# A change to a kernel

A Trainium2 kernel in raw Bass. Each change is traced through the code before it is run; then its result is given, and at the end why.

## The inputs

From the reference program:

~~~python
kernel_name = 'mk_seq_postln_d2_jaxref_r8_2af678'
~~~

The reference program's inputs, by name, type and shape:

~~~text
L0_attn_u: float32 [8, 256, 256]
L0_attn_Wq: float32 [256, 256]
L0_attn_bq: float32 [256]
L0_attn_Wk: float32 [256, 256]
L0_attn_bk: float32 [256]
L0_attn_Wv: float32 [256, 256]
L0_attn_bv: float32 [256]
L0_attn_convq_w: float32 [256, 1, 3]
L0_attn_convq_b: float32 [256]
L0_attn_convk_w: float32 [256, 1, 3]
L0_attn_convk_b: float32 [256]
L0_attn_ssm_kernel: float32 [256, 256]
L0_attn_D_skip: float32 [256]
L0_attn_Wo: float32 [256, 256]
L0_attn_bo: float32 [256]
L0_ffn_ln1_w: float32 [256]
L0_ffn_ln2_w: float32 [256]
L0_ffn_Wq: float32 [256, 256]
L0_ffn_Wk: float32 [256, 256]
L0_ffn_Wv: float32 [256, 256]
L0_ffn_Wo: float32 [256, 256]
L0_ffn_A: float32 [256, 16]
L0_ffn_B: float32 [16, 1024]
L0_ffn_W_in_base: float32 [1024, 256]
L0_ffn_W_up_base: float32 [1024, 256]
L0_ffn_W_down: float32 [256, 1024]
L1_attn_Wq: float32 [256, 256]
L1_attn_Wk: float32 [256, 256]
L1_attn_Wv: float32 [256, 256]
L1_attn_Wo: float32 [256, 256]
L1_ffn_gate_w: float32 [64, 256]
L1_ffn_experts_w1: float32 [64, 176, 256]
L1_ffn_experts_w2: float32 [64, 256, 176]
L1_ffn_shared_gate_up: float32 [704, 256]
L1_ffn_shared_down: float32 [256, 352]
~~~

## The kernel

This version passes the check below. Parts that the changes do not touch are left out, as marked.

~~~python
from contextlib import ExitStack
import numpy as np
import concourse.bass as bass
from concourse import mybir
P = 128
NB, L, D = 8, 256, 256
KT = D // P
TT = L // P
NT = NB * TT
HEADS, HD = 16, 16
PAIR = 2 * HD
GROUPS = P // PAIR
F_MLP = 1024
FT = F_MLP // P
R_MOD = 16
MOD_SCALE = 0.1
E_N, I_N, TOPK = 64, 176, 6
IH = I_N // 2
SH_I = 2 * I_N
SH_TILES = [(0, 128), (128, 128), (256, SH_I - 256)]
PAIRS = NB * L * TOPK
CHUNKS = E_N + (PAIRS - E_N) // P
CAP = P + NB * L
X_ROWS = (E_N + 1) * CAP
# ... lines 25 to 30 stand in the diff
RSQRT_MAGIC = 0x5F3759DF
ROUND = 8388608.0
F32, BF16 = mybir.dt.float32, mybir.dt.bfloat16
I32, U32 = mybir.dt.int32, mybir.dt.uint32
ALU = mybir.AluOpType
ACT = mybir.ActivationFunctionType
AX = mybir.AxisListType.X
VEC = {"bq": 0, "bk": 2, "bv": 4, "cqb": 6, "ckb": 8, "skip": 10, "ln1": 12, "ln2": 14, "cqw": 16, "ckw": 22}
VEC_N = 28
CST = {"ident": 0, "iota": 128, "region": 192, "even": 256, "odd": 257, "chunk": 258}
CST_N = 260
CSB = {"ident": 0, "ones": 128, "before": 256, "mask0": 384, "mask1": 896}
CSB_N = 1408
def constants():
# ... lines 45 to 71 left out
    fwd = np.concatenate([re, im_packed, im[:, :P], re_nyq], 1)
    fwd = fwd.reshape(KT, P, 6 * P).transpose(1, 0, 2)
# ... lines 74 to 77 left out
    inv = np.concatenate([ire, iim], 0).reshape(2 * FREQ_TILES, P, L).transpose(1, 0, 2)
    return {
        "cst": c, "csb": b.astype(mybir.dt.np(BF16)),
        "fwd": np.ascontiguousarray(fwd, np.float32), "inv": np.ascontiguousarray(inv, np.float32),
    }
def build(nc, d):
    x_rows = nc.dram_tensor("x_rows", (X_ROWS, D), F32, kind="Internal").ap()
    y_rows = nc.dram_tensor("y_rows", (CHUNKS * P, D), F32, kind="Internal").ap()
    with ExitStack() as ctx:
        def sb(name, shape, dt=F32):
            return ctx.enter_context(nc.sbuf_tensor(name, shape, dt))
# ... lines 89 to 91 left out
        cst, csb = sb("cst", [P, CST_N]), sb("csb", [P, CSB_N], BF16)
        ident, iota, region = cst[:, 0:128], cst[:, 128:192], cst[:, 192:256]
        even, odd, chunk_no = cst[:, 256:257], cst[:, 257:258], cst[:, 258:260]
        identb, onesb, beforeb = csb[:, 0:128], csb[:, 128:256], csb[:, 256:384]
        mask0, mask1 = csb[:, 384:896], csb[:, 896:1408]
        vec = sb("vec", [P, VEC_N])
        fwd, inv = sb("fwd", [P, KT, 6 * P]), sb("inv", [P, 2 * FREQ_TILES, L])
        ssm = sb("ssm", [P, KT, D])
        a_w = {n: sb(f"a_w{n}", [P, KT, D]) for n in "qkvo"}
        bo = sb("bo", [P, D])
        b_w = {n: sb(f"b_w{n}", [P, KT, D]) for n in "qkv"}
        b_wo = sb("b_wo", [P, KT, D])
        b_a, b_b = sb("b_a", [P, KT, R_MOD]), sb("b_b", [R_MOD, F_MLP])
        w_in, w_up = sb("w_in", [P, KT, F_MLP]), sb("w_up", [P, KT, F_MLP])
        w_down = sb("w_down", [P, FT, D])
        d_w = {n: sb(f"d_w{n}", [P, KT, D]) for n in "qkvo"}
        gate_w = sb("gate_w", [P, KT, E_N])
        sh_gu = sb("sh_gu", [P, KT, 2 * SH_I])
        sh_dn = sb("sh_dn", [P, len(SH_TILES), D])
        X = sb("X", [P, NT, D])
        TOPW = sb("TOPW", [P, NT, TOPK])
        TOPI = sb("TOPI", [P, NT, 8])
        DEST = sb("DEST", [P, NT, TOPK])
        uT = sb("uT", [P, KT, L])
# ... lines 116 to 119 left out
        products = sb("products", [P, 4, FREQ_TILES, D])
        pr = [products[:, n] for n in range(4)]
# ... lines 122 to 127 left out
        for s, r in (("A", qc), ("B", att), ("D", d_kv), ("R", None)):
            nrm[s] = dict(r=r, st=sb(f"st{s}", [P, TT, 6]), mv=sb(f"mv{s}", [P, TT, 2]), v=sb(f"v{s}", [P, TT]),
                          y=sb(f"y{s}", [P, TT]), var=f"n_var{s}", inv=f"n_inv{s}")
        newton = {n: sb(f"newton_{n}", [P, TT], I32 if n == "i" else F32) for n in "it"}
# ... lines 132 to 145 left out
        actT = sb("actT", [P, FT, L])
# ... lines 147 to 155 left out
        pos, hit = sb("pos", [P, TT, E_N]), sb("hit", [P, TT, TOPK, E_N])
        destf, desti = sb("destf", [P, TT, TOPK]), sb("desti", [P, TT * TOPK], I32)
        sgt, sgs, sact = sb("sgt", [P, L]), sb("sgs", [P, L]), sb("sact", [P, len(SH_TILES), L])
        zeros = sb("zeros", [P, D])
        spare = sb("spare", [P, 2])
        cn, cum, before_e = sb("cn", [P, E_N]), sb("cum", [P, E_N]), sb("before_e", [P, E_N])
        shift_e, pad_e = sb("shift_e", [P, E_N]), sb("pad_e", [P, E_N])
# ... lines 163 to 169 stand in the diff
                    at, t[1] = t[1], t[1] + a * b
                    return t[0][0:rows, at:at + a * b].rearrange("p (a b) -> p a b", a=a)
        def ring(n, *shape):
            return [again(*shape) for _ in range(n)]
# ... lines 174 to 187 stand in the diff
            "d_xT d_xT_out d_q d_k_ps d_v d_k_out d_kv d_vh d_o d_r d_x3 d_x3T d_x3T_out d_lg d_max d_ex d_mask "
# ... lines 189 to 195 stand in the diff
            eng.wait_ge(S[name], value)
        def first(b):
            return isinstance(b, int) and b == 0
        def alone(eng):
            if eng.engine == nc.vector.engine:
                eng.memset(spare[:, 0:1], 0.0)
            else:
                eng.tensor_tensor(spare[:, 1:2], ones_row[:, 0:1], ones_row[:, 1:2], ALU.mult).then_inc(S["p_spare"], 1)
        class Chain:
            def __init__(self, eng, name, per):
                self.eng, self.name, self.per, self.k, self.b = eng, name, per, 0, 0
            def start(self, b):
                self.b, self.k = b, 0
            def step(self, ins):
                self.k += 1
                ins.then_inc(S[self.name], 1)
            def wait(self):
                self.eng.wait_ge(S[self.name], self.b * self.per + self.k)
# ... lines 214 to 226 stand in the diff
                    if name in parts:
                        parts[name](b)
            for it in range(3):
                turn(it)
# ... lines 231 to 237 stand in the diff
            def slot(self, n):
                return self.off % n
            def before(self, n):
                return self.i * (RING // n) + self.off // n
        def chunk_loop(eng, skewed, each=None):
            def step(i, off):
                for lag, work in enumerate(skewed):
                    c = Chunk(i, off - lag)
                    if not isinstance(c.no, int) or 0 <= c.no < CHUNKS:
# ... lines 247 to 251 left out
            assert HEAD + turns_in_all * RING == CHUNKS and NT < turns_in_all
            for off in range(HEAD):
                step(0, off)
            if each:
                with eng.Fori(0, NT) as i:
                    body(i)
                    each(i)
                with eng.Fori(NT, turns_in_all) as i:
                    body(i)
            else:
                with eng.Fori(0, turns_in_all) as i:
# ... lines 263 to 266 left out
            if u < GROUPS:
                return [(u, eh, par) for eh in range(KT) for par in range(2)]
            return [((u - GROUPS) // KT, (u - GROUPS) % KT, par) for par in range(2)]
        block = ctx.enter_context(nc.Block())
        def psum(n, a=0, b=512):
            return bank[:, n, a:b]
        def psum3(n):
# ... lines 274 to 304 stand in the diff
            def load(c):
                at = slice(2 * c.no, 2 * c.no + 2) if isinstance(c.no, int) else bass.ds(c.no * 2, 2)
                e, row = nc.values_load_multi_w_load_instructions(table[0:1, at], engines=(sp.engine,), min_val=0,
                                                                  max_val=X_ROWS - P, skip_runtime_bounds_check_because=why)[1]
                e = nc.s_assert_within(e, 0, E_N - 1, skip_runtime_bounds_check_because=why)
                s = c.slot(RING)
                need(sp, "m_xT", c.no - (RING - 1))
                sp.dma_start(xc[s], x_rows[bass.ds(row, P), :].rearrange("p (a b) -> p a b", a=KT)).then_inc(S[f"m_x{s}"], 16)
                need(sp, "m_h", c.no - (RING - 1))
                sp.dma_start(w1[s], d["e_w1"][bass.ds(e, 1)].rearrange("o p k i -> p (o k) i")).then_inc(S[f"m_w{s}"], 16)
                need(sp, "m_y", c.no - (RING - 1))
                sp.dma_start(w2[s], d["e_w2"][bass.ds(e, 1)].rearrange("o p k h -> p (o k) h")).then_inc(S[f"m_w{s}"], 16)
            chunk_loop(sp, [load])
        @block.gpsimd
        def _(pool):
# ... lines 320 to 325 left out
            pool.memset(zeros[:], 0.0).then_inc(S["set_pool"], 1)
            pool.wait_ge(S["ld_u"], 32)
            pool.tensor_tensor(X[:], X[:], bo[:].rearrange("p (o n) -> p o n", o=1).broadcast_to([P, NT, D]),
                               ALU.add).then_inc(S["ub"], 1)
            def A3(b):
                need(pool, "a_pr", b + 1)
                pool.tensor_tensor(Yre, pr[0], pr[1], ALU.subtract)
                pool.tensor_tensor(Yim, pr[2], pr[3], ALU.add).then_inc(S["a_Y"], 1)
            def inverse_root(which):
                m = nrm[which]
                def part(b):
                    need(pool, m["var"], b + 1)
                    pool.tensor_tensor(m["y"][:], m["v"][:], minus_half[:], ALU.pow).then_inc(S[m["inv"]], 1)
                return part
            def D6(b):
                need(pool, "p_spare", b)
                if first(b):
                    pool.wait_ge(S["r_fill"], 16)
                need(pool, "d_dest", b + 1)
                alone(pool)
                for tt in range(TT):
                    for k in range(TOPK):
                        n = tt * TOPK + k
                        pool.indirect_dma_start(x_rows, bass.IndirectOffsetOnAxis(ap=desti[:, n:n + 1].bitcast(U32), axis=0),
# ... lines 350 to 359 stand in the diff
                                            bass.IndirectOffsetOnAxis(ap=rowi[s][:, k:k + 1].bitcast(U32), axis=0)
# ... lines 361 to 371 stand in the diff
                for eh in range(KT):
                    for kt in range(KT):
                        mm = pe.matmul(out[:, eh * L:(eh + 1) * L], w[:, kt, eh * P:(eh + 1) * P], x[:, kt, :],
                                       start=(kt == 0), stop=(kt == KT - 1))
                return mm
            def by_token(out, x, w):
                for tt in range(TT):
                    for kt in range(KT):
                        mm = pe.matmul(out[:, tt * D:(tt + 1) * D], x[:, kt, tt * P:(tt + 1) * P], w[:, kt, :],
                                       start=(kt == 0), stop=(kt == KT - 1))
                return mm
            def turn_tiles(out, x):
                for a in range(2):
                    for b in range(2):
                        t = pe.transpose(out[:, b * 256 + a * P:b * 256 + (a + 1) * P], x[:, a, b * P:(b + 1) * P], ident)
                return t
# ... lines 388 to 394 stand in the diff
                need(pe, "a_r", b)
                project(psum(5), a_w["k"], uT).then_inc(S["a_k"], 1)
                need(pe, "a_q_out", b + 1)
# ... lines 398 to 403 stand in the diff
                            for kt in range(KT):
                                mm = pe.matmul(psum(n, ft * D, (ft + 1) * D), fwd[:, kt, m * P:(m + 1) * P], ssm[:, kt, :],
                                               start=(kt == 0), stop=(kt == KT - 1))
                        mm.then_inc(S["set_pe"], 1)
                need(pe, "a_kv", b + 1)
                need(pe, "a_k_out", b + 1)
                turn_tiles(psum(5), kv).then_inc(S["a_kvT"], 1)
            def A3(b):
                need(pe, "a_kvT_out", b + 1)
                need(pe, "a_v_out", b + 1)
                for n in range(4):
                    for kt in range(KT):
                        mm = pe.matmul(psum(4 + n // 2, (n % 2) * D, (n % 2 + 1) * D), fwd[:, kt, n * P:(n + 1) * P],
                                       kvT[:, kt, :], start=(kt == 0), stop=(kt == KT - 1))
                mm.then_inc(S["a_X"], 1)
            def A4(b):
                need(pe, "a_Y", b + 1)
                for dh in range(KT):
                    for n in range(2 * FREQ_TILES):
                        y = Yre if n < FREQ_TILES else Yim
                        mm = pe.matmul(psum(4, dh * L, (dh + 1) * L), y[:, n % FREQ_TILES, dh * P:(dh + 1) * P],
                                       inv[:, n, :], start=(n == 0), stop=(n == 2 * FREQ_TILES - 1))
                mm.then_inc(S["a_y"], 1)
            def A5(b):
                need(pe, "a_zq", b + 1)
# ... lines 429 to 435 stand in the diff
                                           b_a[:, kt, :], start=(kt == 0), stop=(kt == KT - 1))
                    mm.then_inc(S["set_woa"], 1)
                    pe.wait_ge(S["set_dve"], 2)
                need(pe, "b_xn", b + 1)
                need(pe, "b_act", b * FT)
                turn_tiles(psum(0), xn).then_inc(S["b_hT"], 1)
            def B2(b):
                need(pe, "b_h1", b + 1)
                need(pe, "b_r", b)
                project(psum(1), b_w["q"], h1T).then_inc(S["b_q"], 1)
                project(psum(2), b_w["k"], h1T).then_inc(S["b_k"], 1)
                by_token(psum(3), h1T, b_w["v"]).then_inc(S["b_v"], 1)
            def scores(b, u):
# ... lines 449 to 456 left out
                for h, (g, eh, par) in enumerate(unit_heads(u)):
                    rows = slice(PAIR * g, PAIR * (g + 1))
                    if u < GROUPS:
                        out, qs, ks = psum(n, h * P, (h + 1) * P), slice(0, P), slice(0, P)
                    else:
                        out, qs, ks = psum(n, h * L, (h + 1) * L), slice(P, L), slice(0, L)
                    mm = pe.matmul(out, qm[par][rows, eh, qs], kT[rows, eh, ks], start=False, stop=True,
# ... lines 464 to 499 left out
            def B6a(b):
                need(pe, "b_att", b * 2 + 2)
                turn_tiles(psum(0), att).then_inc(S["b_attT"], 1)
            def B6b(b):
                for kt in range(KT):
                    pe.matmul(bank[0:R_MOD, 1, L:2 * L], b_a[:, kt, :], h2T[:, kt, :], start=(kt == 0), stop=(kt == KT - 1))
                need(pe, "b_attT_out", b + 1)
                for kt in range(KT):
                    mm = pe.matmul(bank[0:R_MOD, 1, 0:L], woa[:, kt, :], attT[:, kt, :], start=(kt == 0), stop=(kt == KT - 1))
# ... lines 509 to 514 stand in the diff
                        need(pe, "b_act", b * FT + f - 2)
                    for kt in range(KT):
                        pe.matmul(psum(n, L, 2 * L), w_up[:, kt, cols], h2T[:, kt, :], start=(kt == 0), stop=(kt == KT - 1))
                    for kt in range(KT):
                        pe.matmul(psum(n, 0, L), w_in[:, kt, cols], h2T[:, kt, :], start=(kt == 0), stop=False)
                    if f == 0:
                        need(pe, "b_mh", b + 1)
                    pe.matmul(psum(n, 0, L), b_b[:, cols], mh[:], start=False, stop=True).then_inc(S["b_gu"], 1)
                return part
            def B8(b):
                for tt in range(TT):
                    for f in range(FT):
                        if tt == 0:
                            need(pe, "b_act", b * FT + f + 1)
                        mm = pe.matmul(psum(1, tt * D, (tt + 1) * D), actT[:, f, tt * P:(tt + 1) * P], w_down[:, f, :],
                                       start=(f == 0), stop=(f == FT - 1))
                mm.then_inc(S["b_dn"], 1)
            def D1(b):
# ... lines 533 to 535 left out
            def D2(b):
                if first(b):
                    pe.wait_ge(S["ld_d"], 128)
# ... lines 539 to 544 left out
            def D3(b):
                need(pe, "d_vh", b + 1)
                by_token(psum(6), vh, d_w["o"]).then_inc(S["d_o"], 1)
            def D4(b):
                need(pe, "d_x3", b + 1)
                turn_tiles(psum(7), x3).then_inc(S["d_x3T"], 1)
            def D4l(b):
# ... lines 552 to 558 left out
            def shared(n):
                at, w = SH_TILES[n]
                def part(b):
                    need(pe, "d_sact", b * 3 + n if n else 0)
                    for g in range(2):
                        for kt in range(KT):
                            mm = pe.matmul(bank[0:w, 7, g * L:(g + 1) * L], sh_gu[:, kt, g * SH_I + at:g * SH_I + at + w],
# ... lines 566 to 568 left out
            def D5(b):
# ... lines 570 to 575 left out
            def SD(b):
# ... lines 577 to 582 left out
            turns(pe, {"A1": A1, "A2": A2, "A3": A3, "A4": A4, "A5": A5, "B1": B1, "B2": B2, "B6a": B6a, "B6b": B6b, "B8": B8,
                       "D1": D1, "D2": D2, "D3": D3, "D4": D4, "D4l": D4l, "D5": D5, "SD": SD,
                       **{f"u{u}": unit(u) for u in range(UNITS + 2)}, **{f"f{f}": mlp(f) for f in range(FT)},
                       **{f"S{n}": shared(n) for n in range(3)}})
            pe.wait_ge(S["d_pos"], NB)
            pe.wait_ge(S["d_base"], NB)
            pe.wait_ge(S["d_dest"], NB)
# ... lines 590 to 612 left out
            def outer(c):
                s, n = c.slot(RING), c.slot(3)
                need(pe, "m_hs", c.no + 1)
                need(pe, "m_y_out", c.no - 1)
                for m in range(2):
                    mm = pe.matmul(psum(6 + c.slot(2), 0, D), hs[n][:, m, :], w2[s][:, m, :], start=(m == 0), stop=(m == 1))
                mm.then_inc(S["m_y"], 1)
# ... lines 620 to 631 stand in the diff
                    need(act, f"a_{n}", b + 1)
                    need(act, used, b)
                    for eh in range(KT):
                        i = act.activation(dst[:, eh, at:at + L], psum(bk, eh * L, (eh + 1) * L), ACT.Identity,
                                           bias=column("b" + n, eh))
                    i.then_inc(S[f"a_{n}_out"], 1)
            def A2(b):
# ... lines 639 to 641 left out
            def B1(b):
# ... lines 643 to 651 left out
            def B2(b):
# ... lines 653 to 675 left out
            def B6a(b):
# ... lines 677 to 679 left out
            def B6b(b):
# ... lines 681 to 689 left out
            def D1(b):
# ... lines 691 to 693 left out
            def D2(b):
# ... lines 695 to 697 left out
            def D4(b):
# ... lines 699 to 701 left out
            def D4m(b):
# ... lines 703 to 713 left out
            turns(act, {"A1": A1, "A2": A2, "B1": B1, "B2": B2, "B6a": B6a, "B6b": B6b, "D1": D1, "D2": D2, "D4": D4, "D4m": D4m,
# ... lines 715 to 719 left out
                need(act, "m_y", c.no - 2)
                act.activation(hs[n], bank[0:IH, 3 + n, 0:2 * P].rearrange("p (a b) -> p a b", a=2), ACT.Silu
                               ).then_inc(S["m_hs"], 1)
            def store(c):
                n = c.slot(3)
                need(act, "m_y_out", c.no + 1)
                rows = slice(c.no * P, (c.no + 1) * P) if isinstance(c.no, int) else bass.ds(c.no * P, P)
# ... lines 727 to 741 stand in the diff
            def col(name, kt, n=1, j=0):
                at = VEC[name] + kt * n + j
                return vec[:, at:at + 1]
            def moments(ch, m, n=TT):
                for t in range(n):
                    i = dve.bn_stats(m["st"][:, t, :], m["r"][:, t, :])
                ch.link(i)
                alone(dve)
                for t in range(n):
                    i = dve.bn_aggr(m["mv"][:, t, :], m["st"][:, t, :])
                ch.link(i)
                return dve.tensor_scalar(m["v"][:, 0:n], m["mv"][:, 0:n, 1], LN_EPS, None, ALU.add)
            def scaled(m, outs):
                for t, out in enumerate(outs):
                    i = dve.tensor_scalar(out, m["r"][:, t, :], m["mv"][:, t, 0:1], m["y"][:, t:t + 1], ALU.subtract, ALU.mult)
                return i
            def rsqrt(ch, m, n):
                v, y, i, t = (a[:, 0:n] for a in (m["v"], m["y"], newton["i"], newton["t"]))
                ch.link(dve.tensor_scalar(i, v.bitcast(I32), 1, None, ALU.logical_shift_right))
                ch.link(dve.tensor_scalar(y.bitcast(I32), i, -1.0, float(RSQRT_MAGIC), ALU.mult, ALU.add))
                for _ in range(3):
                    ch.link(dve.tensor_tensor(t, y, y, ALU.mult))
                    ch.link(dve.tensor_tensor(t, t, v, ALU.mult))
                    ch.link(dve.tensor_scalar(t, t, -0.5, 1.5, ALU.mult, ALU.add))
                    ch.link(dve.tensor_tensor(y, y, t, ALU.mult))
            def slot(b, tt):
                n = b * TT + tt
# ... lines 769 to 775 stand in the diff
                    if n == "q":
                        ca.start(b)
                        need(dve, "a_x1", b)
                    need(dve, f"a_{n}_out", b + 1)
                    for eh in range(KT):
                        i = dve.tensor_scalar(dst[:, eh, :], src[:, eh, 2:2 + L], col(f"c{n}w", eh, 3, 2), col(f"c{n}b", eh),
                                              ALU.mult, ALU.add)
                    ca.link(i)
                    for j in (1, 0):
                        for eh in range(KT):
                            i = dve.scalar_tensor_tensor(dst[:, eh, :], src[:, eh, j:j + L], col(f"c{n}w", eh, 3, j),
                                                         dst[:, eh, :], ALU.mult, ALU.add)
# ... lines 788 to 790 left out
                    if n == "k":
# ... lines 792 to 794 left out
                        dve.tensor_tensor(kv[:], kc[:], v_sb[:], ALU.mult).then_inc(S["a_kv"], 1)
                return part
            def A3(b):
                if first(b):
                    dve.wait_ge(S["set_pe"], 3)
                    for n, t in enumerate((tabA, tabB, tabD)):
                        i = dve.tensor_copy(t[:], psum3(n))
                    i.then_inc(S["set_dve"], 1)
                    dve.wait_ge(S["set_dve"], 1)
                need(dve, "a_X", b + 1)
                need(dve, "a_y", b)
                for n, (bk, tab) in enumerate(((4, tabA), (5, tabB), (4, tabB), (5, tabD))):
                    i = dve.tensor_tensor(pr[n], psum3(bk), tab[:], ALU.mult)
                i.then_inc(S["a_pr"], 1)
            def A4(b):
                need(dve, "a_y", b + 1)
                need(dve, "a_kv", b + 1)
                for eh in range(KT):
                    i = dve.scalar_tensor_tensor(kv[:, eh, :], kv[:, eh, :], col("skip", eh), psum(4, eh * L, (eh + 1) * L),
                                                 ALU.mult, ALU.add)
# ... lines 815 to 818 left out
                dve.tensor_tensor(z[:], kv[:], qc[:], ALU.mult).then_inc(S["a_zq"], 1)
            def A5(b):
                need(dve, "a_o", b + 1)
                if first(b):
                    dve.wait_ge(S["ub"], 1)
                m = nrm["A"]
                dve.tensor_tensor(m["r"][:], psum3(5), slots(X, b), ALU.add).then_inc(S["a_r"], 1)
                need(dve, "a_r", b + 1)
                moments(ca, m).then_inc(S["n_varA"], 1)
            def A5o(b):
                need(dve, "n_invA", b + 1)
                scaled(nrm["A"], [slot(b, tt) for tt in range(TT)]).then_inc(S["a_x1"], 1)
            def A6(b):
# ... lines 832 to 834 left out
                for tt in range(TT):
                    i = dve.scalar_tensor_tensor(xn[:, tt, :], slot(b, tt), 1.0 / D, slot(b, tt), ALU.mult, ALU.mult,
                                                 accum_out=ms[:, tt:tt + 1])
                ca.link(i)
                dve.tensor_scalar(nrm["R"]["v"][:], ms[:], RMS_EPS, None, ALU.add).then_inc(S["n_varR"], 1)
            def A6o(b):
                need(dve, "n_invR", b + 1)
                for tt in range(TT):
                    i = dve.tensor_scalar(xn[:, tt, :], slot(b, tt), nrm["R"]["y"][:, tt:tt + 1], None, ALU.mult)
                i.then_inc(S["b_xn"], 1)
            def B1(b):
                cbn.start(b)
                if first(b):
                    dve.wait_ge(S["set_woa"], 1)
                    dve.tensor_copy(woa[:], psum(1, 0, KT * R_MOD).rearrange("p (k r) -> p k r", k=KT)).then_inc(S["set_dve"], 1)
            def B2(b):
                need(dve, "b_q", b + 1)
                need(dve, "b_s", b * UNITS)
                for par, keep in enumerate((even, odd)):
                    i = dve.tensor_scalar(qm[par][:], psum3(1), keep, None, ALU.mult)
# ... lines 855 to 863 left out
            def divide(tt):
                def part(b):
# ... lines 866 to 869 left out
                    dve.tensor_tensor(att[:, tt, :].rearrange("p (h e) -> p h e", h=HEADS), o[:, :, 0:HD],
                                      rec[:, tt, :].rearrange("p (h o) -> p h o", o=1).broadcast_to([P, HEADS, HD]),
                                      ALU.mult).then_inc(S["b_att"], 1)
                return part
            def B6(b):
                need(dve, "b_tanh", b + 1)
                need(dve, "b_gu", b * FT)
                dve.scalar_tensor_tensor(mh[:], th[:], MOD_SCALE, bank[0:R_MOD, 1, L:2 * L], ALU.mult, ALU.mult
                                         ).then_inc(S["b_mh"], 1)
            def mlp(f):
                def part(b):
# ... lines 881 to 884 left out
                    cbn.link(dve.scalar_tensor_tensor(gs[:, f % 2, :], gt[:, f % 2, :], 1.0, psum(n, 0, L), ALU.add, ALU.mult))
                    dve.scalar_tensor_tensor(actT[:, f, :], gs[:, f % 2, :], 0.5, psum(n, L, 2 * L), ALU.mult, ALU.mult
                                             ).then_inc(S["b_act"], 1)
                return part
            def B8(b):
                need(dve, "b_dn", b + 1)
                m = nrm["B"]
                for tt in range(TT):
                    i = dve.scalar_tensor_tensor(m["r"][:, tt, :], slot(b, tt), 2.0, psum(1, tt * D, (tt + 1) * D), ALU.mult, ALU.add)
                i.then_inc(S["b_r"], 1)
                need(dve, "b_r", b + 1)
                moments(cbn, m).then_inc(S["n_varB"], 1)
                need(dve, "n_invB", b + 1)
                need(dve, "d_r", b)
                need(dve, "d_xT", b)
                scaled(m, [x2[:, tt, :] for tt in range(TT)]).then_inc(S["b_x2"], 1)
            def D2(b):
# ... lines 902 to 905 left out
                dve.tensor_tensor(d_kv[:], d_k[:], psum3(6), ALU.mult).then_inc(S["d_kv"], 1)
                need(dve, "d_kv", b + 1)
                for eh in range(KT):
                    i = dve.tensor_tensor_scan(d_cs[:, eh, :], ones_row[:], d_kv[:, eh, :], 0.0, ALU.mult, ALU.add)
# ... lines 910 to 912 left out
                dve.tensor_tensor(vh[:], psum3(7), d_cs[:], ALU.mult).then_inc(S["d_vh"], 1)
            def D3(b):
# ... lines 915 to 917 left out
                dve.tensor_tensor(m["r"][:], psum3(6), x2[:], ALU.add).then_inc(S["d_r"], 1)
                need(dve, "d_r", b + 1)
                moments(cd, m).then_inc(S["n_varD"], 1)
            def D3o(b):
                need(dve, "n_invD", b + 1)
                need(dve, "d_scat", b * 16 * TT * TOPK)
                need(dve, "d_base", b)
                scaled(nrm["D"], [x3[:, tt, :] for tt in range(TT)]).then_inc(S["d_x3"], 1)
            def D4m(b):
# ... lines 927 to 931 left out
                dve.tensor_scalar(nlg[:], lg8[:, :, 0], -1.0, None, ALU.mult).then_inc(S["d_max"], 1)
            def D4t(b):
# ... lines 934 to 943 left out
            def D4k(b):
                for k in range(TOPK):
                    for tt in range(TT):
                        if k == 0:
                            i = dve.tensor_scalar(mk[:, tt, :], iota, idxf[:, tt, 0:1], None, ALU.is_equal)
                        else:
                            dst = mkb if k == TOPK - 1 else mk
                            i = dve.scalar_tensor_tensor(dst[:, tt, :], iota, idxf[:, tt, k:k + 1], mk[:, tt, :], ALU.is_equal, ALU.add)
                    if k < TOPK - 1:
                        cd.link(i)
                i.then_inc(S["d_mask"], 1)
            def D4w(b):
                cd.link(dve.tensor_reduce(wsum[:], top8[:, :, 0:TOPK], AX, ALU.add))
                cd.link(dve.reciprocal(wrec[:], wsum[:]))
                cd.step(dve.tensor_tensor(slots(TOPW, b), top8[:, :, 0:TOPK],
                                          wrec[:].rearrange("p (t o) -> p t o", o=1).broadcast_to([P, TT, TOPK]), ALU.mult))
                cd.link(dve.tensor_copy(slots(TOPI, b), idxf[:]))
            def shared(n):
                w = SH_TILES[n][1]
                def part(b):
                    need(dve, "d_sgt", b * 3 + n + 1)
                    cd.link(dve.scalar_tensor_tensor(sgs[0:w, :], sgt[0:w, :], 1.0, bank[0:w, 7, 0:L], ALU.add, ALU.mult))
                    if n == 0:
                        need(dve, "d_sd", b)
                    dve.scalar_tensor_tensor(sact[0:w, n, :], sgs[0:w, :], 0.5, bank[0:w, 7, L:2 * L], ALU.mult, ALU.mult
                                             ).then_inc(S["d_sact"], 1)
                return part
            def D5p(b):
                need(dve, "d_rank", b + 1)
                for tt in range(TT):
                    i = dve.tensor_tensor(pos[:, tt, :], psum(6, 128 + tt * E_N, 192 + tt * E_N), region, ALU.add)
                i.then_inc(S["d_pos"], 1)
                for tt in range(TT):
                    cd.link(dve.tensor_tensor(seen[:], seen[:], mkb[:, tt, :], ALU.add))
            def D5h(b):
                need(dve, "d_pos", b + 1)
                for tt in range(TT):
                    for k in range(TOPK):
                        i = dve.scalar_tensor_tensor(hit[:, tt, k, :], iota, idxf[:, tt, k:k + 1], pos[:, tt, :], ALU.is_equal, ALU.mult)
                cd.link(i)
                cd.link(dve.tensor_reduce(destf[:], hit[:], AX, ALU.add))
                need(dve, "d_scat", b * 16 * TT * TOPK)
                cd.step(dve.tensor_copy(slots(DEST, b), destf[:]))
                dve.tensor_copy(desti[:].rearrange("p (t k) -> p t k", t=TT), destf[:]).then_inc(S["d_dest"], 1)
            def SD(b):
                need(dve, "d_sd", b + 1)
                for tt in range(TT):
                    i = dve.tensor_tensor(slot(b, tt), psum(7, tt * D, (tt + 1) * D), x3[:, tt, :], ALU.add)
                i.then_inc(S["d_base"], 1)
            turns(dve, {"A1q": conv("q", q_sb, qc), "A1k": conv("k", k_sb, kc), "A3p": A3, "A4z": A4, "A5n": A5, "A5o": A5o,
                        "A6n": A6, "A6o": A6o, "B1": B1, "B2": B2, **{f"u{u}": unit(u) for u in range(UNITS)},
                        "t0": divide(0), "t1": divide(1), "B6b": B6, **{f"f{f}": mlp(f) for f in range(FT)}, "B8": B8,
                        "D2v": D2, "D3n": D3, "D3o": D3o, "D4m": D4m, "D4t": D4t, "D4k": D4k, "D4w": D4w, "D5p": D5p, "D5h": D5h,
                        **{f"S{n}": shared(n) for n in range(3)}, "SD": SD})
# ... lines 998 to 1002 left out
            cr.link(dve.tensor_scalar(cn[:], tot, 1.0 / P, (P - 1.0) / P - 0.5 + 0.5 / P / 2, ALU.mult, ALU.add))
            cr.link(dve.tensor_scalar(cn[:], cn[:], ROUND, None, ALU.add))
            cr.link(dve.tensor_scalar(cn[:], cn[:], -ROUND, None, ALU.add))
            cr.step(dve.scalar_tensor_tensor(pad_e[:], cn[:], -float(P), tot, ALU.mult, ALU.add))
            cr.link(dve.tensor_tensor_scan(cum[:], ones_row[:, 0:E_N], cn[:], 0.0, ALU.mult, ALU.add))
            for k in range(2):
                cr.step(dve.scalar_tensor_tensor(scr[:, 0, :], cum[:], chunk_no[:, k:k + 1], ones_row[:, 0:E_N], ALU.is_le, ALU.mult,
                                                 accum_out=ce[:, k:k + 1]))
                cr.link(dve.scalar_tensor_tensor(scr[:, 1, :], cum[:], chunk_no[:, k:k + 1], cn[:], ALU.is_le, ALU.mult,
                                                 accum_out=cb[:, k:k + 1]))
                cr.link(dve.scalar_tensor_tensor(scr[:, 2, :], iota, ce[:, k:k + 1], pad_e[:], ALU.is_equal, ALU.mult,
                                                 accum_out=co[:, k:k + 1]))
            cr.link(dve.tensor_tensor(cb[:], chunk_no, cb[:], ALU.subtract))
            cr.link(dve.scalar_tensor_tensor(co[:], cb[:], float(P), co[:], ALU.mult, ALU.add))
            cr.link(dve.scalar_tensor_tensor(crow[:], ce[:], float(CAP), co[:], ALU.mult, ALU.add))
            dve.tensor_scalar(ctab[:, 1::2], crow[:], float(P), float(E_N * CAP), ALU.add, ALU.min)
            dve.tensor_scalar(ctab[:, 0::2], ce[:], float(E_N - 1), None, ALU.min).then_inc(S["r_tab"], 1)
            cr.link(dve.tensor_tensor(before_e[:], cum[:], cn[:], ALU.subtract))
            cr.link(dve.scalar_tensor_tensor(shift_e[:], before_e[:], float(P), region, ALU.mult, ALU.subtract))
# ... lines 1022 to 1029 left out
            def result(c):
# ... lines 1031 to 1033 left out
                dve.tensor_copy(yc[n], psum(6 + c.slot(2), 0, D)).then_inc(S["m_y_out"], 1)
            def tile_of(t, i):
                n = slice(i, i + 1) if isinstance(i, int) else bass.ds(i, 1)
                return t[:, n, :].rearrange("p o k -> p (o k)")
            cw, cf = Chain(dve, "ch_w", 2), Chain(dve, "ch_f", TOPK - 1 + 2 + 1 + 14)
            m = nrm["A"]
            def row_numbers(i):
                cw.start(i)
                for k in range(TOPK):
                    j = dve.scalar_tensor_tensor(look[:, k, :], iota, tile_of(TOPI, i)[:, k:k + 1], shift_e[:],
                                                 ALU.is_equal, ALU.mult)
                cw.link(j)
                cw.link(dve.tensor_reduce(tile_of(ROWF, i), look, AX, ALU.add))
                dve.tensor_tensor(tile_of(ROWF, i), tile_of(ROWF, i), tile_of(DEST, i), ALU.add).then_inc(S["f_rows"], 1)
            chunk_loop(dve, [turned, lambda c: None, result], row_numbers)
            dve.wait_ge(S["f_rows"], NT)
# ... lines 1050 to 1082 stand in the diff
    def transposed(name):
        return tiles(x[name].T)
    def channel(name):
        return x[name].reshape(KT, P, -1).swapaxes(0, 1).reshape(P, -1)
    u = x["L0_attn_u"]
    a = {"u": u, "uT": np.ascontiguousarray(u.swapaxes(1, 2).reshape(NB, KT, P, L).swapaxes(1, 2))}
    a["vec"] = np.concatenate([channel(n) for n in (
# ... lines 1090 to 1092 left out
    a["ssm"] = transposed("L0_attn_ssm_kernel")
# ... lines 1094 to 1096 left out
    for n in "qkv":
        a[f"b_w{n}"] = transposed(f"L0_ffn_W{n}")
    a["b_wo"], a["b_a"], a["b_b"] = tiles(x["L0_ffn_Wo"]), tiles(x["L0_ffn_A"]), x["L0_ffn_B"]
    a["w_in"], a["w_up"], a["w_down"] = (transposed(f"L0_ffn_W_{n}") for n in ("in_base", "up_base", "down"))
    a["gate_w"] = transposed("L1_ffn_gate_w")
    a["sh_gu"] = transposed("L1_ffn_shared_gate_up")
# ... lines 1103 to 1106 left out
def kernel(**inputs):
# ... lines 1108 to 1113 left out
    d["out"] = nc.dram_tensor("out", (NB, L, D), F32, kind="ExternalOutput").ap()
# ... lines 1115 to 1117 left out
~~~

## The check

Each version is built for the chip and then run in the instruction-level simulator with its race detector on. The run must end, and the outputs must be finite and agree with the reference within bounds. A version can fail by a data race, a semaphore race, a deadlock, NaN or inf, wrong values, a read of memory that it has not written, or a refusal by the build. The simulator fills memory that was never written with NaN and refuses most reads of bytes that still belong to an earlier tile. The race detector takes semaphore waits and drains, with what follows from them, as order. Queue order serves between TensorE's matmuls and transposes, except in the row-tile case below; on another engine it does not order a compute instruction's write after an earlier compute instruction's read, whatever the distance. It also counts as data races, when nothing orders them, two engines on one PSUM bank and 32-partition quadrant, reads included; two matmuls from different row tiles of one tiling mode into one bank and quadrant; and two Pool instructions in which different Q7 cores both read or both write the same 16 partitions, the cores being counted from each operand's start partition. A wait on an engine's compute instruction covers its earlier compute instructions. Most reads of SBUF or PSUM bytes last written under another tensor's name are refused, padding included.

## Change 1, to the kernel above

~~~diff
--- before.py
+++ after.py
@@ -25,6 +25,7 @@
 NFFT = 2 * L
 FREQ_TILES = L // P
 RING = 6
+YG = 4
 HEAD = 9
 LN_EPS, RMS_EPS = 1e-5, 1e-6
 NEG = -1e38
@@ -163,7 +164,7 @@
         ce, cb, co, crow = (sb(n, [P, 2]) for n in ("ce", "cb", "co", "crow"))
         ctab, table = sb("ctab", [P, 4]), sb("table", [1, 4 * P], I32)
         scr = sb("scr", [P, 3, E_N])
-        dead = [[t[:].rearrange("p a b -> p (a b)"), 0] for t in (w_in, w_up, w_down, fwd, inv, sh_gu)]
+        dead = [[t[:].rearrange("p a b -> p (a b)"), 0] for t in (w_in, w_up, w_down, fwd, inv, sh_gu, ssm)]
         def again(rows, a, b):
             for t in dead:
                 if t[1] + a * b <= t[0].shape[1]:
@@ -174,14 +175,14 @@
         w2, w1 = ring(RING, IH, 2, D), ring(RING, P, KT, I_N)
         xc = ring(RING, P, KT, P)
         xcT, hs = ring(3, P, KT, P), ring(3, IH, 2, P)
-        yc, outb = ring(3, P, 1, D), ring(2, P, 1, D)
+        yc, outb = ring(3, P, 1, D), ring(YG, P, 1, D)
         yc, outb = [t[:, 0, :] for t in yc], [t[:, 0, :] for t in outb]
-        yg = [actT[:].rearrange("p a b -> p (a b)")[:, 0:TOPK * D].rearrange("p (k d) -> p k d", k=TOPK),
-              products[:].rearrange("p n f d -> p (n f) d")[:, 0:TOPK, :]]
+        yg = [t[:].rearrange("p a b -> p (a b)")[:, 0:TOPK * D].rearrange("p (k d) -> p k d", k=TOPK) for t in (w_in, w_up, actT)]
+        yg.append(products[:].rearrange("p n f d -> p (n f) d")[:, 0:TOPK, :])
         look = hit[:, 0, :, :]
-        ROWF, rowi = sb("ROWF", [P, NT, TOPK]), [sb(f"rowi{n}", [P, TOPK], I32) for n in range(2)]
+        ROWF, rowi = sb("ROWF", [P, NT, TOPK]), [sb(f"rowi{n}", [P, TOPK], I32) for n in range(YG)]
         S = {n: sem(n) for n in (
-            "p_spare n_varA n_varB n_varD n_varR n_invA n_invB n_invD n_invR ld_u ld_uT ld_cst ld_a ld_ssm ld_b ld_d set_pool set_dve set_pe set_tab set_woa ub "
+            "ld_vec ld_mlp p_spare n_varA n_varB n_varD n_varR n_invA n_invB n_invD n_invR ld_u ld_uT ld_cst ld_a ld_ssm ld_b ld_d set_pool set_dve set_pe set_tab set_woa ub "
             "a_q a_k a_v a_q_out a_k_out a_v_out a_qc a_kc a_kv a_kvT a_kvT_out a_X a_pr a_Y a_y a_z a_zq a_o a_r a_x1 "
             "b_ms b_xn b_hT b_h1 b_h2 b_q b_k b_v b_qm b_k_out b_v_out b_s b_max b_exp b_pT b_pT_out b_pv b_att "
             "b_attT b_attT_out b_mod b_tanh b_mh b_gu b_gt b_act b_dn b_r b_x2 "
@@ -189,7 +190,7 @@
             "d_rank d_pos d_dest d_scat d_sg d_sgt d_sact d_sd d_base "
             "ch_a ch_b ch_d ch_r ch_f ch_w r_tot r_tab r_row r_table r_fill "
             "m_w0 m_x0 m_w1 m_x1 m_w2 m_x2 m_w3 m_x3 m_w4 m_x4 m_w5 m_x5 m_xT m_xT_out m_h m_hs m_y m_y_out m_st0 m_st1 m_st2 "
-            "f_rows f_row f_g0 f_g1 f_used f_out f_st0 f_st1").split()}
+            "f_rows f_row f_g0 f_st0 f_g1 f_st1 f_g2 f_st2 f_g3 f_st3 f_used f_sum f_out").split()}
         def need(eng, name, value):
             if isinstance(value, int) and value <= 0:
                 return
@@ -214,13 +215,14 @@
             def link(self, ins):
                 self.step(ins)
                 self.wait()
-        TURN = """B1 A1 D1 A1q A1k B2 A2 u0 D2 u1 A3 u2 D2v D3 u3 A3p u4 D3n A4 u5 D3o t0 D4 u6 A4z D4l u7 A5 u8 D4m A5n u9
-            S0 A5o D4t u10 D4k S1 u11 D5 u12 S2 u13 t1 B6a D4w B6b A6n f0 f1 D5p f2 A6o f3 D5h f4 SD f5 f6 f7 B8 D6""".split()
+        TURN = """B1 A1 D1 A1q A1k B2 A2 u0 D2 u1 D2v A3 u2 D3 A3p u3 D3n u4 A4 u5 D3o t0 D4 u6 A4z D4l u7 A5 u8 D4m A5n u9
+            S0 A5o D4t u10 S1 u11 D4k u12 u13 t1 S2 D5 B6a D4w B6b A6n f0 f1 D5p f2 A6o f3 D5h f4 SD f5 f6 f7 B8 D6""".split()
+        LAST = "D1 D2 D2v D3 D3n D3o D4 D4l D4m D4t D4k D5 D5p D5h D6 S0 S1 S2 D4w SD".split()
         LAG = {"A": 0, "B": 1, "D": 2}
         STAGE = {"u": "B", "t": "B", "f": "B", "S": "D"}
         def turns(eng, parts):
-            def turn(it):
-                for name in TURN:
+            def turn(it, order=TURN):
+                for name in order:
                     b = it - LAG[STAGE.get(name[0], name[0])]
                     if isinstance(b, int) and not 0 <= b < NB:
                         continue
@@ -231,7 +233,7 @@
             with eng.Fori(3, NB) as it:
                 turn(it)
             turn(NB)
-            turn(NB + 1)
+            turn(NB + 1, LAST)
         class Chunk:
             def __init__(self, i, off):
                 self.i, self.off, self.no = i, off, i * RING + off
@@ -274,31 +276,33 @@
             return bank[:, n, :].rearrange("p (a b) -> p a b", a=2)
         @block.sync
         def _(sp):
-            sp.dma_start(cst[:], d["cst"]).then_inc(S["ld_cst"], 16)
-            sp.dma_start(vec[:], d["vec"]).then_inc(S["ld_cst"], 16)
+            sp.dma_start(uT[:], d["uT"][0]).then_inc(S["ld_uT"], 16)
             for n in "qkv":
                 sp.dma_start(a_w[n][:], d[f"a_w{n}"]).then_inc(S["ld_a"], 16)
-            sp.dma_start(uT[:], d["uT"][0]).then_inc(S["ld_uT"], 16)
             sp.dma_start(fwd[:], d["fwd"]).then_inc(S["ld_ssm"], 16)
             sp.dma_start(ssm[:], d["ssm"]).then_inc(S["ld_ssm"], 16)
             sp.dma_start(inv[:], d["inv"]).then_inc(S["ld_ssm"], 16)
             sp.dma_start(a_w["o"][:], d["a_wo"]).then_inc(S["ld_ssm"], 16)
-            for n in "qkv":
-                sp.dma_start(b_w[n][:], d[f"b_w{n}"]).then_inc(S["ld_b"], 16)
-            for t, n in ((b_wo, "b_wo"), (b_a, "b_a"), (b_b, "b_b"), (w_in, "w_in"), (w_up, "w_up"), (w_down, "w_down")):
+            for t, n in ((b_wo, "b_wo"), (b_a, "b_a"), *((b_w[n], f"b_w{n}") for n in "qkv")):
                 sp.dma_start(t[:], d[n]).then_inc(S["ld_b"], 16)
+            for t, n in ((b_b, "b_b"), (w_in, "w_in"), (w_up, "w_up"), (w_down, "w_down")):
+                sp.dma_start(t[:], d[n]).then_inc(S["ld_mlp"], 16)
             for n in "qkvo":
                 sp.dma_start(d_w[n][:], d[f"d_w{n}"]).then_inc(S["ld_d"], 16)
             sp.dma_start(gate_w[:], d["gate_w"]).then_inc(S["ld_d"], 16)
             sp.dma_start(sh_gu[:], d["sh_gu"]).then_inc(S["ld_d"], 16)
             sp.dma_start(sh_dn[:, 0:2, :], d["sh_dn"][0:256].rearrange("(k p) n -> p k n", p=P)).then_inc(S["ld_d"], 16)
             sp.dma_start(sh_dn[0:SH_I - 256, 2, :], d["sh_dn"][256:SH_I]).then_inc(S["ld_d"], 16)
+            def next_uT(b):
+                sp.wait_ge(S["a_v"], b)
+                n = slice(b, b + 1) if isinstance(b, int) else bass.ds(b, 1)
+                sp.dma_start(uT[:], d["uT"][n].rearrange("o p k l -> p (o k) l")).then_inc(S["ld_uT"], 16)
+            next_uT(1)
             sp.wait_ge(S["set_pool"], 1)
             front = x_rows.rearrange("(e c) d -> c e d", c=CAP)[0:P]
             sp.dma_start(front, zeros[:].rearrange("p (o d) -> p o d", o=1).broadcast_to([P, E_N + 1, D])).then_inc(S["r_fill"], 16)
-            with sp.Fori(1, NB) as b:
-                sp.wait_ge(S["a_v"], b)
-                sp.dma_start(uT[:], d["uT"][bass.ds(b, 1)].rearrange("o p k l -> p (o k) l")).then_inc(S["ld_uT"], 16)
+            with sp.Fori(2, NB) as b:
+                next_uT(b)
             sp.wait_ge(S["r_table"], 1)
             sp.wait_ge(S["d_scat"], 16 * TT * TOPK * NB)
             why = "the table was clamped where it was worked out"
@@ -350,10 +354,10 @@
                                                 x3[:, tt, :], None).then_inc(S["d_scat"], 16)
             turns(pool, {"A3p": A3, "D6": D6, "D3n": inverse_root("D"), "A5n": inverse_root("A"), "A6n": inverse_root("R"),
                          "B8": inverse_root("B")})
-            def gather(i, s, nth):
+            def gather(i, s):
                 need(pool, "p_spare", NB + i)
                 need(pool, "f_row", i + 1)
-                need(pool, "f_used", i - 1)
+                need(pool, "f_used", i - YG + 1)
                 alone(pool)
                 for k in range(TOPK):
                     pool.indirect_dma_start(yg[s][:, k, :], None, y_rows,
@@ -361,11 +365,11 @@
                                             ).then_inc(S[f"f_g{s}"], 16)
             for s in range(3):
                 pool.wait_ge(S[f"m_st{s}"], 16 * (CHUNKS // 3))
-            gather(0, 0, 0)
-            gather(1, 1, 0)
-            with pool.Fori(1, NT // 2) as i:
-                gather(i * 2, 0, i)
-                gather(i * 2 + 1, 1, i)
+            for i in range(YG):
+                gather(i, i)
+            with pool.Fori(1, NT // YG) as i:
+                for s in range(YG):
+                    gather(i * YG + s, s)
         @block.tensor
         def _(pe):
             def project(out, w, x):
@@ -388,7 +392,6 @@
             def A1(b):
                 need(pe, "ld_uT", b * 16 + 16)
                 if first(b):
-                    pe.wait_ge(S["ld_cst"], 48)
                     pe.wait_ge(S["ld_a"], 48)
                 need(pe, "a_z", b)
                 project(psum(4), a_w["q"], uT).then_inc(S["a_q"], 1)
@@ -398,6 +401,7 @@
                 project(psum(4), a_w["v"], uT).then_inc(S["a_v"], 1)
             def A2(b):
                 if first(b):
+                    pe.wait_ge(S["ld_cst"], 32)
                     pe.wait_ge(S["ld_ssm"], 64)
                     for n, tile0, tile1 in ((0, 0, 1), (1, 4, 3), (2, 5, 1)):
                         for ft, m in enumerate((tile0, tile1)):
@@ -429,7 +433,7 @@
                 by_token(psum(5), z, a_w["o"]).then_inc(S["a_o"], 1)
             def B1(b):
                 if first(b):
-                    pe.wait_ge(S["ld_b"], 144)
+                    pe.wait_ge(S["ld_b"], 80)
                     for eh in range(KT):
                         for kt in range(KT):
                             mm = pe.matmul(psum(1, eh * R_MOD, (eh + 1) * R_MOD), b_wo[:, kt, eh * P:(eh + 1) * P],
@@ -509,6 +513,8 @@
                 mm.then_inc(S["b_mod"], 1)
             def mlp(f):
                 def part(b):
+                    if f == 0 and first(b):
+                        pe.wait_ge(S["ld_mlp"], 64)
                     n = (0, 2, 3)[f % 3]
                     cols = slice(f * P, (f + 1) * P)
                     if f >= 3:
@@ -620,12 +626,15 @@
             chunk_loop(pe, [turn_rows, inner, outer])
         @block.scalar
         def _(act):
+            act.dma_start(vec[:], d["vec"]).then_inc(S["ld_vec"], 16)
+            act.dma_start(cst[:], d["cst"]).then_inc(S["ld_cst"], 16)
             act.dma_start(csb[:], d["csb"]).then_inc(S["ld_cst"], 16)
+            act.wait_ge(S["ld_a"], 48)
             act.dma_start(X[:], d["u"].rearrange("b (t p) d -> p (b t) d", p=P)).then_inc(S["ld_u"], 16)
             act.dma_start(bo[:], d["bo"]).then_inc(S["ld_u"], 16)
             def column(name, kt):
                 return vec[:, VEC[name] + kt:VEC[name] + kt + 1]
-            act.wait_ge(S["ld_cst"], 48)
+            act.wait_ge(S["ld_vec"], 16)
             act.wait_ge(S["set_pool"], 1)
             def A1(b):
                 for n, dst, at, bk, used in (("q", q_sb, 2, 4, "a_qc"), ("k", k_sb, 2, 5, "a_kc"), ("v", v_sb, 0, 4, "a_kv")):
@@ -727,15 +736,15 @@
                 act.dma_start(y_rows[rows, :], yc[n]).then_inc(S[f"m_st{n}"], 16)
             chunk_loop(act, [lambda c: None, silu, store])
             out = d["out"].rearrange("b (t p) d -> (b t) p d", p=P)
-            def put(i, s):
-                need(act, "f_out", i + 1)
+            def put(i, s, pair):
+                need(act, "f_out", pair + 1)
                 n = slice(i, i + 1) if isinstance(i, int) else bass.ds(i, 1)
                 act.dma_start(out[n].rearrange("o p d -> p (o d)"), outb[s]).then_inc(S[f"f_st{s}"], 16)
-            with act.Fori(0, NT // 2) as i:
-                put(i * 2, 0)
-                put(i * 2 + 1, 1)
-            for s in range(2):
-                act.wait_ge(S[f"f_st{s}"], 16 * (NT // 2))
+            with act.Fori(0, NT // YG) as i:
+                for s in range(YG):
+                    put(i * YG + s, s, i * (YG // 2) + s // 2)
+            for s in range(YG):
+                act.wait_ge(S[f"f_st{s}"], 16 * (NT // YG))
         @block.vector
         def _(dve):
             ca, cbn, cd = Chain(dve, "ch_a", 7), Chain(dve, "ch_b", 12), Chain(dve, "ch_d", 24)
@@ -769,7 +778,8 @@
                 return X[:, n, :] if isinstance(n, int) else X[:, bass.ds(n, 1), :].rearrange("p o d -> p (o d)")
             def slots(t, b):
                 return t[:, b * TT:(b + 1) * TT] if isinstance(b, int) else t[:, bass.ds(b * TT, TT)]
-            dve.wait_ge(S["ld_cst"], 48)
+            dve.wait_ge(S["ld_vec"], 16)
+            dve.wait_ge(S["ld_cst"], 32)
             dve.wait_ge(S["set_pool"], 1)
             def conv(n, src, dst):
                 def part(b):
@@ -1050,33 +1060,37 @@
             def rows(i, s, nth):
                 need(dve, f"f_g{s}", nth * 16 * TOPK)
                 dve.tensor_copy(rowi[s][:], tile_of(ROWF, i)).then_inc(S["f_row"], 1)
-            def combine(i, s, nth):
-                cf.start(i)
-                need(dve, f"f_g{s}", (nth + 1) * 16 * TOPK)
-                need(dve, "f_out", i)
-                r = m["r"][:, 0, :]
+            def combine(pair, i, s, nth):
+                cf.start(pair)
+                need(dve, "f_out", pair)
+                for t in range(2):
+                    need(dve, f"f_g{s + t}", (nth + 1) * 16 * TOPK)
                 for k in range(TOPK):
-                    j = dve.scalar_tensor_tensor(r, yg[s][:, k, :], tile_of(TOPW, i)[:, k:k + 1], tile_of(X, i) if k == 0 else r,
-                                                 ALU.mult, ALU.add)
+                    for t in range(2):
+                        r = m["r"][:, t, :]
+                        j = dve.scalar_tensor_tensor(r, yg[s + t][:, k, :], tile_of(TOPW, i + t)[:, k:k + 1],
+                                                     tile_of(X, i + t) if k == 0 else r, ALU.mult, ALU.add)
                     if k < TOPK - 1:
                         cf.link(j)
-                j.then_inc(S["f_used"], 1)
-                need(dve, "f_used", i + 1)
-                need(dve, f"f_st{s}", nth * 16)
-                cf.link(moments(cf, m, 1))
-                rsqrt(cf, m, 1)
-                scaled(m, [outb[s]]).then_inc(S["f_out"], 1)
-            rows(0, 0, 0)
-            rows(1, 1, 0)
-            for s in range(2):
-                combine(s, s, 0)
-                rows(2 + s, s, 1)
-            with dve.Fori(1, NT // 2 - 1) as i:
-                for s in range(2):
-                    combine(i * 2 + s, s, i)
-                    rows(i * 2 + (2 + s), s, i + 1)
-            for s in range(2):
-                combine(NT - 2 + s, s, NT // 2 - 1)
+                j.then_inc(S["f_used"], 2)
+                need(dve, "f_used", (pair + 1) * 2)
+                cf.link(moments(cf, m))
+                rsqrt(cf, m, 2)
+                for t in range(2):
+                    need(dve, f"f_st{s + t}", nth * 16)
+                scaled(m, outb[s:s + 2]).then_inc(S["f_out"], 1)
+            for s in range(YG):
+                rows(s, s, 0)
+            def group(i, last=False):
+                for h in range(YG // 2):
+                    combine(i * (YG // 2) + h, i * YG + 2 * h, 2 * h, i)
+                    if not last:
+                        for s in (2 * h, 2 * h + 1):
+                            rows(i * YG + (YG + s), s, i + 1)
+            group(0)
+            with dve.Fori(1, NT // YG - 1) as i:
+                group(i)
+            group(NT // YG - 1, True)
 def layouts(x):
     def tiles(a, p=P):
         return np.ascontiguousarray(a.reshape(-1, p, a.shape[-1]).swapaxes(0, 1))
~~~

### Trace

1. Hunks in diff order.
 - `YG = 4` is added.
 - `dead` gains `ssm`.
 - `outb` grows to 4 slots. `yg` becomes w_in, w_up, actT, products. `rowi` grows to 4. New semaphores are ld_vec, ld_mlp, f_sum, f_g2/3 and f_st2/3.
 - `TURN` is reordered, and `LAST` is used for turn NB+1.
 - Sync loads are reordered: ld_b is cut to 5 DMAs, ld_mlp has 4, and `next_uT(1)` comes before the x_rows fill.
 - Pool `gather` uses 4 slots.
 - PE start-up waits change. ACT loads vec and cst.
 - `put`, `rows` and `combine` work per pair and per group of four.

2. Space in `dead`, counted in elements per partition: w_in, w_up and w_down 2048 each, fwd 1536, inv 1024, sh_gu 1408, ssm 512.
 - w2 (6×512) takes w_in whole and w_up 0–1024.
 - w1 (6×352) takes w_up to 1728 and w_down to 1408.
 - xc (6×256) takes w_up to 1984, w_down to 1920 and fwd to 768.
 - xcT fills fwd to 1536, and hs takes inv to 768.
 - yc takes the last 256 of inv and sh_gu 0–512.
 - outb takes three at sh_gu 512–1280, and the fourth lands at ssm 0–256.
 All fit. No outb lies in w_in or w_up, so it is disjoint from `yg`. Dedicated SBUF growth is two rowi tiles of 24 bytes each.

3. Can a gather into w_in or w_up overwrite live w2/w1/xc? CHUNKS = 64 + 12224//128 = 159, and Pool waits `m_st{s}` ≥ 16*53 for all three. The last stores follow m_y_out, then m_y, then the loads, so every ring use is finished. The views keep the parent tensor's name. ssm was last read by PE in the first A2, long before. This closes.

4. Start-up counts.
 - ld_cst now gets cst and csb, 32 in all. The printed waits are 32 on PE A2 and DVE.
 - ld_vec is 16. ld_b is 5×16 = 80, and B1 waits 80. ld_mlp is 64, and `mlp(0)` waits 64 at b=0, a Python int in turn 1.
 - b_b, w_in, w_up and w_down are first read in f0 or later. b_a and b_wo stay under ld_b.
 - PE A1 reads only uT and a_w. `ident` is first used in A2, after its ld_cst wait. ACT A1 reads only vec; later ACT work follows PE's ld_cst wait through a_kvT.
 Other waits on ld_cst in omitted lines are not shown.

5. Does `next_uT(1)` block Sync in a cycle? It waits a_v ≥ 1. PE A1 needs ld_uT 16, ld_a 48 and a_q_out. ACT needs ld_a 48, ld_vec and set_pool, and Pool sets set_pool before it waits ld_u. None needs a later Sync DMA, so r_fill is only issued later. ld_uT's second increment follows a_v, which follows PE's wait for 16, so it is ordered. The Fori then starts at 2, so each b is loaded once.

6. TURN per engine.
 - PE keeps A3 u2 D3 u3 u4 A4; only D5 and S2 move, to `u12 u13 S2 D5 B6a`. D5 needs the mask, and DVE D4k stands before u12. S2 needs d_sact b*3+2 from DVE S1, which stands before u11. B6a needs DVE t1, ahead of DVE S2. No cycle appears.
 - DVE runs `u1 D2v u2 A3p u3 D3n`. D2v's PE source D2 precedes u1, A3p's source A3 precedes u2, and D3n's source D3 precedes u3. PE D3 needs d_vh from D2v, which now comes earlier.
 - Pool keeps A3p, D3n, A5n, A6n, B8, D6.

7. Same-engine hazards from the moved DVE parts. `mk` is rewritten in the next D4k. The last reader bumps d_mask, PE D5 follows it, and D5p waits d_rank. `sgs` in S1 is overwritten after S0's read because d_sgt follows PE S1, which waits d_sact b*3+1. `cd` counts steps in trace order, and the total per turn is unchanged.

8. LAST holds all 20 D and S names.
 - PE: D1 D2 D3 D4 D4l D5 S0 S1 S2 SD. DVE: D2v … D4k D5p D5h S0 S1 S2 D4w SD.
 - D5 uses bank 6 and S0 bank 7. S0's lack of a d_sact wait is covered because D4's transpose was drained by ACT before D4l.
 - D4t followed directly by D4k already occurred in the old final turn, where the B units are skipped.
 - S0 no longer stands between DVE D4m and D4t. The lines of D4t are omitted, so this ordering is not fully visible; d_max closes D4m, and ACT's exp follows it.
 - Pool D6 needs d_dest, from D5h.

9. Gather against rows. Gathers 0–3 need f_row 1–4, and `rows(s, s, 0)` gives those. Gather 4 needs f_used ≥ 1, met at 2 after pair 0; gather 6 needs ≥ 3, met at 4; gather 15 needs ≥ 12, met when pair 5 (tiles 10 and 11) is done. Slot 3's earlier tile 11 belongs to pair 5, so that is exact. f_g{s} gains 96 per gather; combine waits (nth+1)*96, and the next gather waits f_used after that. rowi is rewritten only once f_g shows its gather done. p_spare is NB+i in sequence.

10. Combine. Pairs are 0,1 in group 0; 2–5 in the Fori with i = 1,2; 6,7 in group 3. Links per pair: 5 in the sum, 2 inside moments, 1 outside, 14 in rsqrt, which is 22. ch_f's `per` is 5+2+1+14 = 22, and `cf.start(pair)` agrees. Each k writes r[0] and r[1], and the link on the second covers both before k+1. `need(dve, "f_out", pair)` orders r, st and y reuse. TT = 2 fits st, mv, v, y and newton.

11. Output. `scaled` writes outb[s:s+2] after f_st ≥ nth*16 on both. `put` waits f_out ≥ pair+1 with pair = i*2 + s//2. Each f_st ends at 64, the final wait. A slot's next store follows f_out, which follows DVE's f_st wait, so increments stay ordered.

12. `j.then_inc(S["f_used"], 2)` raises a compute semaphore by 2. The Trainium skill's overview lists compute semaphores as incremented by 1 and DMA ones by 16. Does this make it a refusal? No printed line shows a builder check on it. The waits at (pair+1)*2 agree with the step, so the value logic holds; the legality stays a residual doubt. f_sum is never used and harms nothing.

13. No fault follows from the printed lines. The riskiest new access is the gather into w_in/w_up over the old weight rings, closed by `pool.wait_ge(S[f"m_st{s}"], 16 * (CHUNKS // 3))`. Remaining doubts are the increment of 2 (a refusal) and the hidden D4t waits in LAST (a race). The forecast is that it passes.

Verdict before the run: it passes the check (chance of passing: 82 in 100).

### Result

The version passed the check.

## Why change 1 passed

A near version failed with a semaphore race:

~~~text
SemaphoreRace: Activation (I-2837) waits for semaphore $115 ld_ssm >= 16, which can be met by SP (I-56) (incremented it to 16) and also by SP (I-59) (incremented it to 64): on hardware the wait may pass after either.
~~~

From that version to this one:

~~~diff
--- before.py
+++ after.py
@@ -630,5 +630,5 @@
             act.dma_start(cst[:], d["cst"]).then_inc(S["ld_cst"], 16)
             act.dma_start(csb[:], d["csb"]).then_inc(S["ld_cst"], 16)
-            act.wait_ge(S["ld_ssm"], 16)
+            act.wait_ge(S["ld_a"], 48)
             act.dma_start(X[:], d["u"].rearrange("b (t p) d -> p (b t) d", p=P)).then_inc(S["ld_u"], 16)
             act.dma_start(bo[:], d["bo"]).then_inc(S["ld_u"], 16)
~~~

The place most easily broken is the new Scalar wait that holds the `X` load back. Sync issues three DMAs on `ld_a` (`for n in "qkv"`), each adding 16, so the total is 48, and `act.wait_ge(S["ld_a"], 48)` can pass only when all three have added. Nothing printed adds to `ld_a` later, so one set of increments meets the wait.

The near version had `act.wait_ge(S["ld_ssm"], 16)` there. Four DMAs share `ld_ssm` (`fwd`, `ssm`, `inv`, `a_w["o"]`), 64 in all. The message says 16 can be met by SP I-56, which brought it to 16, and by SP I-59, which brought it to 64: likely the `fwd` load and the `a_w["o"]` load.

The deciding rule, from the message, is that a wait must not be one that can also be met by an increment it did not count, when that increment is ordered neither after the wait nor after the increments it counted. The Trainium skill's DMA page gives the ground: a DMA's engines finish independently, and with two DMAs in flight on one semaphore an intermediate value does not tell which bytes landed.

The wait holds back the loads of `X` and `bo` and the Scalar work queued behind them; the use of `X` and `bo` is guarded by `ld_u` (`pool.wait_ge(S["ld_u"], 32)`). The near version might therefore have given right values on a chip (not run).

The trace in hindsight. The forecast was right. Recounted: `dead` fills to 256 of `ssm`, CHUNKS is 159 (three times 53), `ch_f` takes 22 links, each `f_st` ends at 64, gather 15 needs 12. Step 5 came nearest the critical line with "ACT needs ld_a 48", but tested it only for a cycle; whether 48 is the full total of three DMAs sharing `ld_a` was not asked, and step 13 named the gather instead. Steps 7 and 8 rested partly on left-out lines (PE's `D5` in step 7; the D4 drain, `D4t` and the exp in step 8). The pass settles for the checker the doubts of steps 12 and 13: the increment of 2 on `f_used` is accepted, and the `LAST` order raises no race.

To carry over. When a change adds a wait on a semaphore that several DMAs increment, add up all of them: here the full total of 48 on `ld_a` passed, while 16 of 64 on `ld_ssm` was a semaphore race, though the wait was only there to delay a load.
